# A change to a kernel

A Trainium2 kernel in raw Bass. Each change is traced through the code before it is run; then its result is given, and at the end why.

## The kernel

This version passes the check below. Parts that the changes do not touch are left out, as marked.

~~~python
from contextlib import ExitStack
import concourse.bass as bass
from concourse import mybir
F32 = mybir.dt.float32
F32R = mybir.dt.float32r
BF16 = mybir.dt.bfloat16
U32 = mybir.dt.uint32
ALU = mybir.AluOpType
ACT = mybir.ActivationFunctionType
AX = mybir.AxisListType
P = 128
BANK = 512
EPS = 1e-5
MASKED = -3.0e38
# ... lines 15 to 18 left out
        self.S = self.S_in + 1
# ... lines 20 to 22 left out
        self.NT = -(-self.S // P)
        self.T = [min(P, self.S - P * t) for t in range(self.NT)]
# ... lines 25 to 34 left out
class ExpertWeights:
# ... lines 36 to 45 left out
    def load(self, eng, name):
        sh, RC, C = self.sh, self.sh.RC, self.sh.RC + self.sh.NS
        router_w, wg_r, wu_r, wd_r, wg_s, wu_s, wd_s = self.sources
        def one(dst, src):
            eng.dma_start(dst, src).then_inc(self.loaded[name], 16)
# ... lines 51 to 62 left out
def attention_phase(nc, sem, sh, front, experts, h2_dram, x, tok_Wv, tok_bv, tok_Wo, tok_bo, decay_w,
                    wq, bq, wk, bk, wv, bv, wo, bo):
    S, D, NT, T, B = sh.S, sh.D, sh.NT, sh.T, sh.B
    BAND = P + sh.TAPS
    GROUPS, UNITS = 4, 7
# ... lines 68 to 70 left out
    ROWS = 3 * sh.HD
    with ExitStack() as ctx:
        def sb(name, shape, dt=F32):
            return ctx.enter_context(nc.sbuf_tensor(name, shape, dt))
        bank = [ctx.enter_context(nc.psum_tensor(f"bank{i}", [P, BANK], F32)) for i in range(8)]
        bank_max, bank_exp = bank[0:2], bank[2:4]
# ... lines 77 to 84 stand in the diff
        w_mix = [sb(f"w_mix_{s}", [P, 2, D], F32R) for s in ("hi", "lo")]
        w_q = [sb(f"w_q_{s}", [P, 2, D], F32R) for s in ("hi", "lo")]
        w_k = [sb(f"w_k_{s}", [P, 2, D], F32R) for s in ("hi", "lo")]
        w_v = [sb(f"w_v_{s}", [P, 2, D], F32R) for s in ("hi", "lo")]
        w_o = sb("w_o", [P, 2, D])
        bias_mix = sb("bias_mix", [P, D])
        bias_v = sb("bias_v", [P, D])
        bias_o = sb("bias_o", [P, D])
        bias_q = sb("bias_q", [P, 2])
        bias_k = sb("bias_k", [P, 2])
        x_in = [sb(f"x_in{p}", [P, NT, D]) for p in range(2)]
        q_flat, k_flat, mixed, *nT = front
# ... lines 97 to 119 left out
        rows_loaded = [[sem(f"rows_loaded{p}_{h}") for h in range(2)] for p in range(2)]
# ... lines 121 to 131 left out
        max_scores = sem("max_scores")
        max_taken = sem("max_taken")
        exp_scores = sem("exp_scores")
# ... lines 135 to 145 left out
        raw = {n: flat0[:, 512 * i:512 * (i + 1)].rearrange("p (k d) -> p k d", k=2)
               for i, n in enumerate(("wq", "wk", "wv", "tv", "to"))}
        perm = {n: flat1[:, 512 * i:512 * (i + 1)].rearrange("p (k d) -> p k d", k=2)
                for i, n in enumerate(("wq", "wk"))}
# ... lines 150 to 157 left out
        bias_row = {n: resid[0][0:1, i, :] for i, n in enumerate(("wq", "wk"))}
        bias_perm = {n: out_rows[0][0:1, i, :] for i, n in enumerate(("wq", "wk"))}
        one = resid[0][0:1, 2, 0:1]
# ... lines 161 to 165 left out
        with nc.Block() as block:
# ... lines 167 to 170 left out
            zeroed = sem("zeroed")
            idents = sem("idents")
# ... lines 173 to 202 left out
                eng.dma_start(toep, bass.AP(taps_dram.tensor, 0, [[1, P], [1, BAND]])).then_inc(toep_in, 16)
                eng.dma_start(w_o[:, :, :], chunked(wo)).then_inc(late_loaded, 16)
                eng.dma_start(bias_v[:, :], per_row(bv)).then_inc(late_loaded, 16)
                eng.dma_start(bias_o[:, :], per_row(bo)).then_inc(late_loaded, 16)
            @block.gpsimd
# ... lines 208 to 220 stand in the diff
                    eng.memset(val[p][:, :, :, :], 1.0)
                    eng.memset(k_rows[p][:, :, :].bitcast(F32), 1.0)
# ... lines 223 to 229 stand in the diff
                        last = eng.transpose(bank[j][:, i * P:(i + 1) * P],
                                             raw["to"][:, i, j * P:(j + 1) * P], ident[:, :])
                last.then_inc(toT_ps, 1)
                eng.wait_ge(toT_sb, 1)
                for j in range(2):
# ... lines 235 to 242 left out
                for i, n in enumerate(("wq", "wk")):
# ... lines 244 to 248 left out
            def _(eng):
                chain = [0]
                def link(ins):
                    chain[0] += 1
                    ins.then_inc(v_chain, 1)
                    eng.wait_ge(v_chain, chain[0])
                link(eng.memset(one, 1.0))
                eng.wait_ge(mix_loaded, MIX_LOADS)
                link(eng.tensor_reduce(decay_sum, decay_b, AX.X, ALU.add))
                link(eng.memset(bvb, 1.0))
                for k in range(2):
                    link(eng.tensor_scalar(bvb[:, k, :], bvb[:, k, :], bv_col[:, k:k + 1], decay_sum,
                                           ALU.mult, ALU.mult))
                eng.wait_ge(toT_ps, 1)
# ... lines 263 to 269 stand in the diff
                for j in range(2):
                    link(eng.tensor_copy(w_mix[0][:, j, :], bank[2 + j][:, 0:D]))
                    link(eng.tensor_tensor(w_mix[1][:, j, :], bank[2 + j][:, 0:D], w_mix[0][:, j, :].bitcast(F32),
                                           ALU.subtract))
                link(eng.tensor_tensor(bias_mix[:, :], bank[4][:, 0:D], bo_b, ALU.add))
                eng.wait_ge(qkv_loaded, QKV_LOADS)
                for n, scale in (("wq", sh.HD ** -0.5), ("wk", 1.0)):
                    for e in range(2):
                        for h in range(2):
                            for k in range(2):
                                dst = perm[n][:, k, 128 * e + 64 * h:128 * e + 64 * h + 64]
                                src = raw[n][:, k, 128 * h:128 * h + 128].rearrange("p (j e f) -> p j e f", j=4, e=2)
                                eng.tensor_scalar(dst.rearrange("p (f j) -> p j f", j=4), src[:, :, e, :],
                                                  scale, None, ALU.mult)
                            dst = bias_perm[n][:, 128 * e + 64 * h:128 * e + 64 * h + 64]
                            src = bias_row[n][:, 128 * h:128 * h + 128].rearrange("p (j e f) -> p j e f", j=4, e=2)
                            last = eng.tensor_scalar(dst.rearrange("p (f j) -> p j f", j=4), src[:, :, e, :],
                                                     scale, None, ALU.mult)
                link(last)
                eng.sem_inc(bias_set, 1)
                for full, (hi, lo) in ((perm["wq"], w_q), (perm["wk"], w_k), (raw["wv"], w_v)):
                    link(eng.tensor_copy(hi[:, :, :], full))
                    link(eng.tensor_tensor(lo[:, :, :], full, hi[:, :, :].bitcast(F32), ALU.subtract))
                eng.wait_ge(bias_ps, 1)
                eng.tensor_copy(bias_q[:, :], bank[5][:, 0:2])
                eng.tensor_copy(bias_k[:, :], bank[5][:, 2:4])
# ... lines 296 to 301 left out
        class Step:
            def __init__(self, b, i, first_dense):
                self.b, self.i, self.first = b, i, first_dense
                self.real = b + 2 * i if isinstance(i, int) else b
                self.mix = 0 <= self.real + 3 < B
                self.front = 0 <= self.real + 2 < B
                self.maxima = 0 <= self.real + 1 < B
                self.attend = 0 <= self.real < B
                self.finish = 0 <= self.real - 1 < B
                names = self.names(self.real)
                self.dense = {n: first_dense + k for k, n in enumerate(names)}
                self.after = first_dense + len(names)
            @staticmethod
            def names(b):
                mix, front, maxima, attend, finish = (0 <= b + d < B for d in (3, 2, 1, 0, -1))
                return (["hid0", "hid1"] * front + ["maxT1"] * attend + ["val0"] * maxima
                        + ["nT0", "nT1", "q0", "q1", "k0", "k1"] * front + ["maxT0"] * maxima
                        + ["out0", "out1"] * finish + ["conv0", "conv1"] * mix + ["val1"] * maxima)
            def at(self, stage_shift, per, c):
                return (self.b + stage_shift) * per + c + self.i * (2 * per)
            def turn(self, stage_shift, per=1, c=0):
                n = self.b + stage_shift
                return (n // 2) * per + c + self.i * per
# ... lines 325 to 327 left out
            def read_before(self, name):
                names = self.names(self.real - 1)
                return self.first - len(names) + names.index(name) + 1 + self.i * (2 * DENSE)
# ... lines 331 to 347 left out
        MAX_UNITS = [(0, (0, 1, 2, 3)), (1, (0, 1)), (1, (2, 3)), (2, (0,)), (2, (1,)), (2, (2,)), (2, (3,))]
        EXP_UNITS = [(0, (0,)), (0, (1,)), (0, (2,)), (0, (3,)), (1, (0, 1)), (1, (2, 3)), (2, (0, 1, 2, 3))]
        KEYS_OF = [P, 2 * P, S]
        with nc.Block() as block:
            @block.tensor
            def _(eng):
# ... lines 354 to 360 left out
                def split_product(out, pairs):
                    terms = [(a[i], m[j]) for a, m in pairs for i, j in ((0, 0), (0, 1), (1, 0))]
                    for n, (a, m) in enumerate(terms):
                        last = eng.matmul(out, a, m, start=(n == 0), stop=(n == len(terms) - 1),
                                          skip_group_check=True)
                    return last
                def split_rows(bank_, out, pairs, first):
                    terms = [(a[i], m[j]) for a, m in pairs for i, j in ((0, 0), (0, 1), (1, 0))]
                    for n, (a, m) in enumerate(terms):
                        last = eng.matmul(out, a, m, start=(first and n == 0), stop=(n == len(terms) - 1),
                                          skip_group_check=True)
                    return last
                def conv(st, j):
                    if j == 0:
                        eng.wait_ge(x_loaded[(st.b + 1) % 2], st.turn(3, 32, 32))
                    ps = open_bank(st, f"conv{j}")
                    xs = x_in[(st.b + 1) % 2]
                    for t in range(NT):
                        n = min(BAND, S - t * P)
                        kk = sh.T_in[t]
                        last = eng.matmul(ps[:, t * P:t * P + n], xs[0:kk, t, j * P:(j + 1) * P],
                                          band[0:kk, 0:n], start=(t == 0), stop=(t == NT - 1),
                                          skip_group_check=True)
                    close(last)
                def by_token(st, name, tiles, lhs, rhs):
                    ps = open_bank(st, name)
                    for n, t in enumerate(tiles):
                        tok = slice(t * P, t * P + T[t])
                        last = split_rows(ps, ps[0:T[t], n * D:(n + 1) * D],
# ... lines 390 to 392 left out
                def hid_rows(st, n):
                    if n == 0:
                        eng.wait_ge(dense_read, st.read_before("conv1"))
                    by_token(st, f"hid{n}", [(0, 1), (2,)][n], mixed, w_mix)
                def normed_T(st, j):
                    ps = open_bank(st, f"nT{j}")
                    if j == 0:
                        eng.wait_ge(normed_done, st.at(2, NT, NT))
                    for t in range(NT):
                        last = eng.transpose(ps[:, t * P:t * P + T[t]], normed[0:T[t], t, j * P:(j + 1) * P],
                                             ident[0:T[t], 0:T[t]])
                    close(last)
                def query_key(st, name, j, w):
                    ps = open_bank(st, f"{name}{j}")
                    if name == "q" and j == 0:
                        par, k = st.product("nT1")
                        eng.wait_ge(dense_read, k + 1)
                    src = nT[st.b % 2]
                    close(split_product(ps[:, 0:S], [([w[0][:, k, j * P:(j + 1) * P], w[1][:, k, j * P:(j + 1) * P]],
                                                      [src[0][:, k, :], src[1][:, k, :]]) for k in range(2)]))
                def values(st, n):
                    by_token(st, f"val{n}", [(0, 1), (2,)][n], nT[(st.b + 1) % 2], w_v)
                def out_rows_(st, n):
                    if n == 0:
                        eng.wait_ge(attn_done, st.at(-1, 2, 2))
                    ps = open_bank(st, f"out{n}")
                    for m, t in enumerate([(0, 1), (2,)][n]):
                        for k in range(2):
                            last = eng.matmul(ps[0:T[t], m * D:(m + 1) * D], attnT[:, k, t * P:t * P + T[t]],
                                              w_o[:, k, :], start=(m == 0 and k == 0), stop=(k == 1),
                                              skip_group_check=True)
                    close(last)
                def max_T(st, half, shift):
                    ps = open_bank(st, f"maxT{half}")
                    eng.wait_ge(max_taken, st.at(shift, GROUPS * UNITS, 2 * UNITS * (half + 1)))
                    for t in range(NT):
# ... lines 429 to 478 stand in the diff
                        eng.wait_ge(odd_kept if e else even_kept, st.at(shift, 2, g // 2))
                    eng.wait_ge(probs_masked, st.at(shift, GROUPS * NT, g * NT + t + 1))
                    kk = T[t]
                    for j in range(4):
                        last = eng.matmul(bank_pv[e][32 * j:32 * j + 32, t * P:S],
                                          val[par][0:kk, t, 4 * (g // 2) + j, 32 * e:32 * e + 32],
                                          probs[g % 2][0:kk, j, OFF[t]:OFF[t] + CUT[t]],
                                          start=(t == 0), stop=(t == NT - 1),
                                          tile_position=(0, 32 * j), skip_group_check=True)
                    if t == NT - 1:
                        last.then_inc(pv_done, 1)
# ... lines 490 to 522 stand in the diff
                def take_hi(st, name, dst, rows=P, bias=None):
                    par, k = st.product(name)
                    eng.wait_ge(dense_done, k + 1)
                    src = bank_dense[par][0:rows, 0:S]
                    if bias is None:
                        ins = eng.activation(dst, src, ACT.Copy)
                    else:
# ... lines 530 to 536 stand in the diff
                    eng.activation(sum_of[e][:, :], bank_pv[e][:, 0:S], ACT.Copy, scale=strip_half[:, 1 - e:2 - e])
                    eng.activation(attn_of[e][:, :], bank_pv[e][:, 0:S], ACT.Copy, scale=strip_half[:, e:e + 1])\
                        .then_inc(odd_kept if e else even_kept, 1)
                def exps(st, g, u):
                    n = g * UNITS + u
                    if u == 0 and not (isinstance(st.i, int) and st.b == 0 and g < 2):
                        eng.wait_ge(pv_done, st.at(0, GROUPS, g - 1))
                    eng.wait_ge(exp_scores, st.at(0, GROUPS * UNITS, n + 1))
                    t, heads = EXP_UNITS[u]
                    w = CUT[t]
                    first = heads[0]
                    eng.activation(probs[g % 2][0:T[t], first:first + len(heads), OFF[t]:OFF[t] + w],
                                   bank_exp[n % 2][0:T[t], 0:len(heads) * w].rearrange("k (m w) -> k m w", w=w),
                                   ACT.Exp).then_inc(exp_done, 1)
                def step(st):
                    for n in range(GROUPS * UNITS):
# ... lines 553 to 579 stand in the diff
                HALF_1_AT, HALF_0_AT = (10, 11, 12, 14, 15), (22, 23, 25, 26, 27)
                HI = ["maxT1", "nT0", "nT1", "q0", "q1", "k0", "k1", "maxT0", "conv0", "conv1"]
                def take_lo(st, name, dst, hi, rows=P, bias=None):
                    par, k = st.product(name)
                    eng.wait_ge(dense_hi, st.hi_at + [m for m in HI if m in st.dense].index(name) + 1)
                    src = bank_dense[par][0:rows, 0:S]
                    if bias is None:
                        ins = eng.tensor_tensor(dst, src, hi.bitcast(F32), ALU.subtract)
                    else:
                        ins = eng.scalar_tensor_tensor(out=dst, in0=src, scalar=bias, in1=hi.bitcast(F32),
                                                       op0=ALU.add, op1=ALU.subtract)
                    ins.then_inc(dense_read, 1)
                def maxima(st, g, u):
                    n = g * UNITS + u
                    eng.wait_ge(max_scores, st.at(1, GROUPS * UNITS, n + 1))
                    t, heads = MAX_UNITS[u]
                    hf, e = g // 2, g % 2
                    w = KEYS_OF[t]
                    src = bank_max[n % 2][0:T[t], 0:len(heads) * w].rearrange("q (m w) -> q m w", w=w)
                    first = 4 * e + heads[0]
                    dst = neg_max[0:T[t], t, hf, first:first + len(heads)]
                    eng.tensor_reduce(dst, src, AX.X, ALU.max, negate=True).then_inc(max_taken, 1)
                def hid_out(st, n):
                    par, k = st.product(f"hid{n}")
                    if n == 0 and not (isinstance(st.i, int) and st.b < 0):
                        eng.wait_ge(resid_done, st.at(0, NT, NT))
                    eng.wait_ge(dense_done, k + 1)
                    for m, t in enumerate([(0, 1), (2,)][n]):
                        last = eng.tensor_tensor(hid[st.b % 2][0:T[t], t, :], bank_dense[par][0:T[t], m * D:(m + 1) * D],
                                                 bias_mix[0:T[t], :], ALU.add)
                    last.then_inc(dense_read, 1)
# ... lines 611 to 618 left out
                def norm(st):
                    eng.wait_ge(rstd_done, st.at(2, 1, 1))
                    for t in range(NT):
                        eng.tensor_scalar(normed[0:T[t], t, :], hid[st.b % 2][0:T[t], t, :],
                                          moments[0:T[t], t, 0:1], rstd[0:T[t], t:t + 1],
                                          ALU.subtract, ALU.mult).then_inc(normed_done, 1)
                def values(st, n):
                    par, k = st.product(f"val{n}")
                    eng.wait_ge(dense_done, k + 1)
                    for m, t in enumerate([(0, 1), (2,)][n]):
                        dst = val[(st.b + 1) % 2][0:T[t], t, :, :].rearrange("k a (q f) -> k a q f", q=4)[:, :, 0::3, :]
                        src = bank_dense[par][0:T[t], m * D:(m + 1) * D].rearrange("k (a e f) -> k a e f", e=2, f=16)
                        b = bias_v[0:T[t], :].rearrange("k (a e f) -> k a e f", e=2, f=16)
                        last = eng.tensor_tensor(dst, src, b, ALU.add)
                    last.then_inc(dense_read, 1)
                def out_sum(st, n):
                    if n == 0:
                        eng.wait_ge(resid_done, st.at(-1, NT, NT))
                        if not (isinstance(st.i, int) and st.b - 1 < 2):
                            eng.wait_ge(stored[(st.b - 1) % 2], st.turn(-3, 32, 32))
                    par, k = st.product(f"out{n}")
                    eng.wait_ge(dense_done, k + 1)
                    for m, t in enumerate([(0, 1), (2,)][n]):
# ... lines 642 to 645 left out
                def gather_sums(st, half, shift, piece):
                    if piece == 0:
                        wait_alone(eng, joined, st.at(shift, 2, half + 1), passed_dve)
                        eng.stream_shuffle(sums[:, :], sums_swapped[:, :], [(i + 16) % 32 for i in range(32)])\
                            .then_inc(sums_ready, 1)
                    else:
                        if piece == 1:
                            eng.wait_ge(sums_ready, st.at(shift, 2, half + 1))
                        cols = slice((piece - 1) * (S // 4), piece * (S // 4))
                        eng.reciprocal(recip[:, cols], sums[:, cols]).then_inc(recip_done, 1)
                def step(st):
                    for n in range(GROUPS * UNITS):
# ... lines 658 to 683 stand in the diff
                        if st.attend and n in HALF_0_AT:
                            gather_sums(st, 0, 0, HALF_0_AT.index(n))
                        if st.finish and n in (21, 22):
                            out_sum(st, n - 21)
                        if st.mix and n in (24, 25):
                            j = n - 24
                            take_lo(st, f"conv{j}", mixed[1][:, j, :], mixed[0][:, j, :])
# ... lines 691 to 698 left out
            def _(eng):
                def mask(st, g, t):
                    last_unit = (4, 6, 7)[t]
                    wait_alone(eng, exp_done, st.at(0, GROUPS * UNITS, g * UNITS + last_unit), passed_pool)
                    d = T[t]
                    blk = probs[g % 2][0:d, :, OFF[t]:OFF[t] + d]
                    eng.affine_select(out=blk, in_=blk, compare_op=ALU.is_ge, fill=0.0, base=0,
                                      pattern=[[0, 4], [1, d]], channel_multiplier=-1).then_inc(probs_masked, 1)
# ... lines 707 to 711 left out
                def normalise(st, half, shift):
                    if shift == 0:
                        if st.finish:
# ... lines 715 to 718 left out
                    eng.wait_ge(joined, st.at(shift, 2, half + 1))
                    eng.wait_ge(recip_done, st.at(shift, 8, 4 * half + 4))
                    eng.tensor_tensor(attnT[:, half, :], attn_raw[:, :], recip[:, :], ALU.mult).then_inc(attn_done, 1)
                def join(st, half, shift):
                    if not (isinstance(st.i, int) and st.b + shift == 0 and half == 0):
                        eng.wait_ge(sums_ready, st.at(shift, 2, half))
                        eng.wait_ge(attn_done, st.at(shift, 2, half))
                    eng.wait_ge(even_kept, st.at(shift, 2, half + 1))
                    eng.wait_ge(odd_kept, st.at(shift, 2, half + 1))
# ... lines 728 to 730 left out
                def residual(st):
                    par = (st.b + 1) % 2
                    eng.wait_ge(dense_read, st.read_before("hid1"))
                    if st.finish:
# ... lines 735 to 739 left out
                def step(st):
                    if st.front:
# ... lines 742 to 758 left out
            def _(eng):
# ... lines 760 to 773 left out
                def rows(st, half):
# ... lines 775 to 778 left out
                    if st.attend:
                        eng.wait_ge(exp_done, st.at(0, GROUPS * UNITS, 2 * UNITS * (half + 1)))
                    for flat, dst, order in ((q_flat, q_rows, (0, 0, 1)), (k_flat, k_rows, (0, 1, 0))):
                        for c in range(2):
                            for n, part in enumerate(order):
                                eng.dma_start(dst[par][64 * c + 16 * n:64 * c + 16 * n + 16, 4 * half:4 * half + 4, :]
                                              .bitcast(F32),
                                              flat[part][64 * half:64 * half + 64, c, :].bitcast(F32)
                                              ).then_inc(rows_loaded[par][half], 16)
                    for c in range(2):
                        at, slots = 64 * c + ROWS, slice(4 * half, 4 * half + 4)
                        eng.dma_start(q_rows[par][at:at + 2, slots, :].bitcast(F32),
                                      q_rows[par][at + 2:at + 4, slots, :].bitcast(F32)
                                      ).then_inc(rows_loaded[par][half], 16)
                def max_rows(st, half, shift):
# ... lines 794 to 796 left out
                    for c in range(2):
                        for part in range(2):
                            row_ = 64 * c + ROWS + part
                            eng.dma_start(q_rows[par][row_:row_ + 1, 4 * half:4 * half + 4, :].bitcast(F32),
                                          maxT[part][4 * c:4 * c + 4, half, :].bitcast(F32)).then_inc(max_loaded[par][half], 16)
                def load_experts(st):
                    for h in range(2):
                        eng.wait_ge(rows_loaded[st.b % 2][h], st.turn(0, 224, 224))
# ... lines 805 to 834 left out
def expert_phase(nc, sem, sh, experts, h2_dram, out):
    S, D, NT, T, B, E = sh.S, sh.D, sh.NT, sh.T, sh.B, sh.E
# ... lines 837 to 841 left out
    with ExitStack() as ctx:
        def sb(name, shape, dt=F32):
            return ctx.enter_context(nc.sbuf_tensor(name, shape, dt))
        bank = [ctx.enter_context(nc.psum_tensor(f"ebank{i}", [P, BANK], F32)) for i in range(8)]
        bank_gate, bank_up, bank_y, bank_prep = bank[0:2], bank[2:4], bank[4:6], bank[6:8]
        ident = sb("e_ident", [P, P])
# ... lines 848 to 860 left out
        nT = [[sb(f"e_normedT{p}_{s}", [P, 2, S], F32R) for s in ("hi", "lo")] for p in range(2)]
# ... lines 862 to 916 left out
        class Step:
# ... lines 918 to 926 left out
            def turn(self, shift, per, c=0):
                return ((self.n + shift) // 2) * per + c + self.i * per
# ... lines 929 to 946 left out
        with nc.Block() as block:
            @block.tensor
            def _(eng):
                eng.wait_ge(e_consts, 1)
                def split3(out, pairs, first):
                    terms = [(a[i], m[j]) for a, m in pairs for i, j in ((0, 0), (0, 1), (1, 0))]
                    for n, (a, m) in enumerate(terms):
                        last = eng.matmul(out, a, m, start=(first and n == 0), stop=(n == len(terms) - 1),
                                          skip_group_check=True)
# ... lines 956 to 959 left out
                def normed_T(st):
                    for j in range(2):
                        open_prep(st, j)
                        if j == 0:
                            eng.wait_ge(e_normed_done, st.at(1, NT, NT))
                        for t in range(NT):
                            last = eng.transpose(bank_prep[j][:, t * P:t * P + T[t]],
                                                 normed[0:T[t], t, j * P:(j + 1) * P], ident[0:T[t], 0:T[t]])
                        last.then_inc(prep_done, 1)
                def router(st):
# ... lines 970 to 973 left out
                    for t in range(NT):
                        tok = slice(t * P, t * P + T[t])
                        for k in range(2):
# ... lines 977 to 979 left out
                            last = eng.matmul(bank_prep[0][0:T[t], 2 * E * t:2 * E * t + E], src[1][:, k, tok],
                                              w_router[:, k, 0, :], start=False, stop=(k == 1),
                                              skip_group_check=True)
# ... lines 983 to 1035 left out
            def _(eng):
# ... lines 1037 to 1052 left out
                def keep_h2(st):
                    par = (st.n + 1) % 2
                    eng.wait_ge(h2_loaded[par], st.turn(1, 32, 32))
                    if not st.early(1):
                        eng.wait_ge(y_stored[par], st.turn(-1, 32, 32))
# ... lines 1058 to 1087 left out
            def _(eng):
# ... lines 1089 to 1101 left out
                def norm_stats(st):
                    par = (st.n + 1) % 2
                    eng.wait_ge(h2_loaded[par], st.turn(1, 32, 32))
# ... lines 1105 to 1109 left out
                def norm(st):
                    eng.wait_ge(e_rstd_done, st.at(1, 1, 1))
                    for t in range(NT):
                        eng.tensor_scalar(normed[0:T[t], t, :], h2[(st.n + 1) % 2][0:T[t], t, :],
                                          moments[0:T[t], t, 0:1], rstd[0:T[t], t:t + 1],
                                          ALU.subtract, ALU.mult).then_inc(e_normed_done, 1)
                def routing(st, part):
                    count = [0]
                    def link(ins):
                        ins.then_inc(route, 1)
                        count[0] += 1
                        wait_alone(eng, route, st.at(1, ROUTE, part[1] + count[0]), passed_dve)
# ... lines 1122 to 1159 left out
                def result(st):
                    eng.wait_ge(h2_kept, st.at(-1, 1, 1))
                    eng.wait_ge(down_done, st.at(-1, C, C))
                    rows = y_rows[(st.n - 1) % 2]
                    for b, tiles in enumerate(TILES):
                        for m, t in enumerate(tiles):
                            ins = eng.tensor_tensor(rows[0:T[t], t, :], bank_y[b][0:T[t], m * D:(m + 1) * D],
# ... lines 1167 to 1173 left out
                def step(st):
                    for c in range(C):
# ... lines 1176 to 1185 left out
                        if st.prep:
# ... lines 1187 to 1190 left out
                            if c == 3:
                                for j in range(2):
                                    eng.wait_ge(nT_hi_done, st.at(1, 2, j + 1))
                                    dst = nT[(st.n + 1) % 2]
# ... lines 1195 to 1206 left out
            def _(eng):
                eng.memset(ident[:, :], 0.0).then_inc(e_zeroed, 1)
                eng.wait_ge(e_zeroed, 1)
                eng.affine_select(out=ident[:, :], in_=ident[:, :], compare_op=ALU.not_equal, fill=1.0,
                                  base=0, pattern=[[-1, P]], channel_multiplier=1)
# ... lines 1212 to 1221 left out
                def weigh(st, c):
                    eng.wait_ge(lo_done, st.at(0, C, c - 1))
                    wait_alone(eng, hidden_done, st.at(0, C, c + 1), passed_pool)
                    if c == sh.NS:
                        eng.wait_ge(comb_loaded[st.n % 2], st.turn(0, 32, 32))
# ... lines 1227 to 1236 left out
            def _(eng):
# ... lines 1238 to 1241 left out
                def step(st):
# ... lines 1243 to 1245 left out
                    if st.finish:
                        n = st.n - 1 + 2 * st.i
                        rows = y_rows[(st.n - 1) % 2]
                        wait_alone(eng, y_read, st.at(-1, 1, 1), passed_sp)
                        eng.dma_start(out[n, 0:FULL, :].rearrange("(t p) d -> p t d", p=P),
                                      rows[:, 0:NT - 1, :]).then_inc(y_stored[(st.n - 1) % 2], 16)
                        eng.dma_start(out[n, FULL:, :], rows[0:T[-1], NT - 1, :])\
                            .then_inc(y_stored[(st.n - 1) % 2], 16)
                    if st.prep:
# ... lines 1255 to 1261 left out
                        wait_alone(eng, comb_stored[par], st.turn(1, 16, 16), passed_sp)
# ... lines 1263 to 1271 left out
def audio_tower(nc, x, tok_Wv, tok_bv, tok_Wo, tok_bo, decay_w, wq, bq, wk, bk, wv, bv, wo, bo,
# ... lines 1273 to 1275 left out
    with ExitStack() as ctx:
        def sem(name):
            return ctx.enter_context(nc.semaphore(name))
        def sb(name, shape, dt=F32):
            return ctx.enter_context(nc.sbuf_tensor(name, shape, dt))
        with ExitStack() as first_use:
            front = [[first_use.enter_context(nc.sbuf_tensor(f"{name}_{part}", [P, 2, sh.S], F32R))
                      for part in ("hi", "lo")] for name in ("q_flat", "k_flat", "mixed", "normedT0", "normedT1")]
        experts = ExpertWeights(sh, sb, sem, router_w, wg_r, wu_r, wd_r, wg_s, wu_s, wd_s)
        attention_phase(nc, sem, sh, front, experts, h2_dram, x, tok_Wv, tok_bv, tok_Wo, tok_bo, decay_w,
# ... lines 1286 to 1306 left out
~~~

## The check

Each version is built for the chip and then run in the instruction-level simulator with its race detector on. The run must end, and the outputs must be finite and agree with the reference within bounds. A version can fail by a data race, a semaphore race, a deadlock, NaN or inf, wrong values, a read of memory that it has not written, or a refusal by the build. The simulator fills memory that was never written with NaN and refuses most reads of bytes that still belong to an earlier tile. The race detector takes semaphore waits and drains, with what follows from them, as order. Queue order serves between TensorE's matmuls and transposes, except in the row-tile case below; on another engine it does not order a compute instruction's write after an earlier compute instruction's read, whatever the distance. It also counts as data races, when nothing orders them, two engines on one PSUM bank and 32-partition quadrant, reads included; two matmuls from different row tiles of one tiling mode into one bank and quadrant; and two Pool instructions in which different Q7 cores both read or both write the same 16 partitions, the cores being counted from each operand's start partition. A wait on an engine's compute instruction covers its earlier compute instructions. Most reads of SBUF or PSUM bytes last written under another tensor's name are refused, padding included.

## Change 1, to the kernel above

~~~diff
--- before.py
+++ after.py
@@ -77,8 +77,8 @@
         bank_pv = bank[4:6]
         bank_dense = bank[6:8]
         ident = sb("ident", [P, P])
-        ident_bf = sb("ident_bf", [P, P], BF16)
-        causal = sb("causal", [P, 4, P], BF16)
+        own_row = sb("own_row", [P, 2, P], BF16)
+        causal = sb("causal", [P, 2, 4, P], BF16)
         band = sb("band", [P, BAND])
         strip_half = sb("strip_half", [P, 2])
         minus_half = sb("minus_half", [P, NT])
@@ -208,13 +208,22 @@
             def _(eng):
                 eng.memset(row, 0.0).then_inc(row_set, 1)
                 eng.memset(ident[:, :], 0.0).then_inc(zeroed, 1)
-                eng.memset(causal[:, :, :], 0.0).then_inc(zeroed, 1)
-                eng.wait_ge(zeroed, 2)
+                eng.memset(causal[:, :, :, :], 0.0).then_inc(zeroed, 1)
+                eng.memset(own_row[:, :, :], 0.0).then_inc(zeroed, 1)
+                eng.wait_ge(zeroed, 3)
                 eng.affine_select(out=ident[:, :], in_=ident[:, :], compare_op=ALU.not_equal, fill=1.0,
                                   base=0, pattern=[[-1, P]], channel_multiplier=1).then_inc(idents, 1)
-                eng.affine_select(out=causal[:, :, :], in_=causal[:, :, :], compare_op=ALU.is_ge,
-                                  fill=MASKED, base=0, pattern=[[0, 4], [-1, P]],
-                                  channel_multiplier=1).then_inc(idents, 1)
+                for c in range(2):
+                    rows = slice(64 * c, 64 * c + 64)
+                    eng.wait_ge(idents, 1 + 4 * c)
+                    for h in range(2):
+                        eng.affine_select(out=own_row[rows, h, :], in_=own_row[rows, h, :],
+                                          compare_op=ALU.not_equal, fill=1.0, base=64 * h, pattern=[[-1, P]],
+                                          channel_multiplier=1).then_inc(idents, 1)
+                        eng.affine_select(out=causal[rows, h, :, :], in_=causal[rows, h, :, :],
+                                          compare_op=ALU.is_ge, fill=MASKED, base=64 * h,
+                                          pattern=[[0, 4], [-1, P]], channel_multiplier=1).then_inc(idents, 1)
+                eng.wait_ge(idents, 9)
                 eng.memset(minus_half[:, :], -0.5)
                 eng.memset(moments[:, :, :], 1.0)
                 for p in range(2):
@@ -223,7 +232,7 @@
                     eng.memset(q_rows[p][:, :, :].bitcast(F32), 0.0)
             @block.tensor
             def _(eng):
-                eng.wait_ge(idents, 2)
+                eng.wait_ge(idents, 9)
                 eng.wait_ge(mix_loaded, MIX_LOADS)
                 for i in range(2):
                     for j in range(2):
@@ -263,7 +272,6 @@
                 eng.tensor_copy(toT[:, 0, :], bank[0][:, 0:D])
                 link(eng.tensor_copy(toT[:, 1, :], bank[1][:, 0:D]))
                 eng.sem_inc(toT_sb, 1)
-                link(eng.tensor_copy(ident_bf[:, :], ident[:, :]))
                 link(eng.tensor_reduce(strip_half[:, :], ident[:, :].rearrange("p (j e f) -> p e j f", j=4, e=2),
                                        AX.XY, ALU.add))
                 eng.wait_ge(mix_ps, 1)
@@ -429,50 +437,65 @@
                         last = eng.transpose(ps[0:8, t * P:t * P + T[t]], neg_max[0:T[t], t, half, :],
                                              ident[0:T[t], 0:T[t]])
                     close(last)
-                def scores_for_max(st, g, u):
+                def open_max(st, g, u):
                     n = g * UNITS + u
-                    par = n % 2
                     if u == 0 and g % 2 == 0:
                         eng.wait_ge(rows_loaded[(st.b + 1) % 2][g // 2], st.turn(1, 224, 224))
                     if not (st.b + 1 == 0 and isinstance(st.i, int) and n < 2):
                         eng.wait_ge(max_taken, st.at(1, GROUPS * UNITS, n - 1))
-                    ps = bank_max[par]
+                def scores_for_max(st, g, u, m):
+                    ps = bank_max[(g * UNITS + u) % 2]
                     t, heads = MAX_UNITS[u]
                     q, k = q_rows[(st.b + 1) % 2], k_rows[(st.b + 1) % 2]
                     w = KEYS_OF[t]
-                    c = g % 2
-                    for m, j in enumerate(heads):
-                        slot = 4 * (g // 2) + j
-                        eng.matmul(ps[0:T[t], m * w:(m + 1) * w],
-                                   q[64 * c:64 * c + 64, slot, t * P:t * P + T[t]],
-                                   k[64 * c:64 * c + 64, slot, 0:w], start=(m == 0), stop=False,
-                                   skip_group_check=True)
-                    d = T[t]
-                    dst = ps[0:d, 0:len(heads) * w].rearrange("q (m w) -> q m w", w=w)[:, :, t * P:t * P + d]
-                    eng.matmul(dst, ident_bf[0:d, 0:d], causal[0:d, 0:len(heads), 0:d], start=False, stop=True,
-                               skip_group_check=True).then_inc(max_scores, 1)
-                def scores_for_exp(st, g, u):
+                    rows, slot = slice(64 * (g % 2), 64 * (g % 2) + 64), 4 * (g // 2) + heads[m]
+                    eng.matmul(ps[0:T[t], m * w:(m + 1) * w], q[rows, slot, t * P:t * P + T[t]],
+                               k[rows, slot, 0:w], start=(m == 0), stop=False, skip_group_check=True)
+                def hide_later_keys(g, u):
+                    ps = bank_max[(g * UNITS + u) % 2]
+                    t, heads = MAX_UNITS[u]
+                    w, d, m = KEYS_OF[t], T[t], len(heads)
+                    rows = slice(64 * (g % 2), 64 * (g % 2) + 64)
+                    for h in range(2):
+                        part, first = min(64, d - 64 * h), 64 * h
+                        dst = ps[0:d, 0:m * w].rearrange("q (m w) -> q m w", w=w)[:, :, t * P + first:t * P + d]
+                        group = slice(rows.start, rows.start + part)
+                        last = eng.matmul(dst, own_row[group, h, 0:d], causal[group, h, 0:m, first:d],
+                                          start=False, stop=(h == 1), skip_group_check=True)
+                    last.then_inc(max_scores, 1)
+                def open_exp(st, g, u):
                     n = g * UNITS + u
-                    par = n % 2
                     if u == 0 and g % 2 == 0:
                         eng.wait_ge(max_loaded[st.b % 2][g // 2], st.turn(0, 64, 64))
                     if not (st.b == 0 and isinstance(st.i, int) and n < 2):
                         eng.wait_ge(exp_done, st.at(0, GROUPS * UNITS, n - 1))
-                    ps = bank_exp[par]
+                def scores_for_exp(st, g, u, m):
+                    ps = bank_exp[(g * UNITS + u) % 2]
                     t, heads = EXP_UNITS[u]
                     q, k = q_rows[st.b % 2], k_rows[st.b % 2]
                     w = CUT[t]
-                    c = g % 2
-                    for m, j in enumerate(heads):
-                        slot = 4 * (g // 2) + j
-                        last = eng.matmul(ps[0:T[t], m * w:(m + 1) * w],
-                                          k[64 * c:64 * c + 64, slot, t * P:t * P + T[t]],
-                                          q[64 * c:64 * c + 64, slot, t * P:S],
-                                          start=(m == 0), stop=(m == len(heads) - 1), skip_group_check=True)
-                    last.then_inc(exp_scores, 1)
+                    c, slot = 1 - g % 2, 4 * (g // 2) + heads[m]
+                    last = eng.matmul(ps[0:T[t], m * w:(m + 1) * w],
+                                      k[64 * c:64 * c + 64, slot, t * P:t * P + T[t]],
+                                      q[64 * c:64 * c + 64, slot, t * P:S],
+                                      start=(m == 0), stop=(m == len(heads) - 1), skip_group_check=True)
+                    if m == len(heads) - 1:
+                        last.then_inc(exp_scores, 1)
+                def scores(st, g, u):
+                    if st.maxima:
+                        open_max(st, g, u)
+                    if st.attend:
+                        open_exp(st, g, u)
+                    for m in range(4):
+                        if st.maxima and m < len(MAX_UNITS[u][1]):
+                            scores_for_max(st, g, u, m)
+                        if st.attend and m < len(EXP_UNITS[u][1]):
+                            scores_for_exp(st, g, u, m)
+                    if st.maxima:
+                        hide_later_keys(g, u)
                 def products_with_values(st, g, shift, t):
                     par = (st.b + shift) % 2
-                    e = g % 2
+                    e = 1 - g % 2
                     if g == 0 and t == 0:
                         eng.wait_ge(dense_read, st.read_before("val1"))
                     if t == 0 and not (st.b == 0 and isinstance(st.i, int) and g < 2):
@@ -490,33 +513,39 @@
                 def step(st):
                     for n in range(GROUPS * UNITS):
                         g, u = divmod(n, UNITS)
-                        if st.maxima:
-                            scores_for_max(st, g, u)
-                        if st.attend:
-                            scores_for_exp(st, g, u)
-                        if st.front and n in (0, 1):
-                            hid_rows(st, n)
-                        if n == 3 and st.attend:
+                        scores(st, g, u)
+                        if n == 1 and st.front:
+                            hid_rows(st, 0)
+                            hid_rows(st, 1)
+                        if u == 4:
+                            for t in range(NT):
+                                if g == 0 and st.finish:
+                                    products_with_values(st, 3, -1, t)
+                                if g > 0 and st.attend:
+                                    products_with_values(st, g - 1, 0, t)
+                        if n == 5 and st.attend:
                             max_T(st, 1, 0)
-                        if 2 <= u < 2 + NT:
-                            if g == 0 and st.finish:
-                                products_with_values(st, 3, -1, u - 2)
-                            if g > 0 and st.attend:
-                                products_with_values(st, g - 1, 0, u - 2)
-                        if st.maxima and n in (5, 26):
-                            values(st, (5, 26).index(n))
-                        if st.front and n in (7, 8):
-                            normed_T(st, n - 7)
-                        if st.front and n in (10, 12):
-                            query_key(st, "q", (n - 10) // 2, w_q)
-                        if st.front and n in (14, 15):
-                            query_key(st, "k", n - 14, w_k)
+                        if n == 5 and st.maxima:
+                            values(st, 0)
+                        if n == 8 and st.front:
+                            normed_T(st, 0)
+                            normed_T(st, 1)
+                        if n == 10 and st.front:
+                            query_key(st, "q", 0, w_q)
+                            query_key(st, "q", 1, w_q)
+                        if n == 13 and st.front:
+                            query_key(st, "k", 0, w_k)
+                            query_key(st, "k", 1, w_k)
                         if n == 16 and st.maxima:
                             max_T(st, 0, 1)
-                        if st.finish and n in (20, 21):
-                            out_rows_(st, n - 20)
-                        if st.mix and n in (23, 24):
-                            conv(st, n - 23)
+                        if n == 20 and st.finish:
+                            out_rows_(st, 0)
+                            out_rows_(st, 1)
+                        if n == 23 and st.mix:
+                            conv(st, 0)
+                            conv(st, 1)
+                        if n == 26 and st.maxima:
+                            values(st, 1)
                 run_steps(eng, step)
             @block.scalar
             def _(eng):
@@ -530,7 +559,7 @@
                         ins = eng.activation(dst, src, ACT.Identity, bias=bias)
                     ins.then_inc(dense_hi, 1)
                 def keep(st, g, shift):
-                    half, e = divmod(g, 2)
+                    half, e = g // 2, 1 - g % 2
                     if not (isinstance(st.i, int) and st.b + shift == 0 and half == 0):
                         eng.wait_ge(joined, st.at(shift, 2, half))
                     eng.wait_ge(pv_done, st.at(shift, GROUPS, g + 1))
@@ -553,27 +582,29 @@
                         g, u = divmod(n, UNITS)
                         if st.attend:
                             exps(st, g, u)
-                        if n == 3 and st.attend:
+                        if n == 5 and st.attend:
                             take_hi(st, "maxT1", maxT[0][0:8, 1, :], 8)
-                        if st.front and n in (7, 8):
-                            take_hi(st, f"nT{n - 7}", nT[st.b % 2][0][:, n - 7, :])
                         if n == 5 and st.finish:
                             keep(st, 3, -1)
+                        if st.front and n == 8:
+                            for j in range(2):
+                                take_hi(st, f"nT{j}", nT[st.b % 2][0][:, j, :])
+                        if st.front and n == 10:
+                            if not (isinstance(st.i, int) and st.b == -2):
+                                for h in range(2):
+                                    eng.wait_ge(rows_loaded[(st.b + 1) % 2][h], st.turn(1, 224, 224))
+                            for j in range(2):
+                                take_hi(st, f"q{j}", q_flat[0][:, j, :], bias=bias_q[:, j:j + 1])
                         if n in (12, 19, 26) and st.attend:
                             keep(st, (12, 19, 26).index(n), 0)
-                        if st.front and n in (10, 12):
-                            if n == 10:
-                                if not (isinstance(st.i, int) and st.b == -2):
-                                    for h in range(2):
-                                        eng.wait_ge(rows_loaded[(st.b + 1) % 2][h], st.turn(1, 224, 224))
-                            j = (n - 10) // 2
-                            take_hi(st, f"q{j}", q_flat[0][:, j, :], bias=bias_q[:, j:j + 1])
-                        if st.front and n in (14, 15):
-                            take_hi(st, f"k{n - 14}", k_flat[0][:, n - 14, :], bias=bias_k[:, n - 14:n - 13])
+                        if st.front and n == 13:
+                            for j in range(2):
+                                take_hi(st, f"k{j}", k_flat[0][:, j, :], bias=bias_k[:, j:j + 1])
                         if n == 16 and st.maxima:
                             take_hi(st, "maxT0", maxT[0][0:8, 0, :], 8)
-                        if st.mix and n in (23, 24):
-                            take_hi(st, f"conv{n - 23}", mixed[0][:, n - 23, :])
+                        if st.mix and n == 23:
+                            for j in range(2):
+                                take_hi(st, f"conv{j}", mixed[0][:, j, :])
                 run_steps(eng, step)
             @block.vector
             def _(eng):
@@ -658,26 +689,26 @@
                         g, u = divmod(n, UNITS)
                         if st.maxima:
                             maxima(st, g, u)
-                        if st.front and n in (1, 2):
-                            hid_out(st, n - 1)
-                            if n == 2:
+                        if st.front and n in (2, 3):
+                            hid_out(st, n - 2)
+                            if n == 3:
                                 norm_stats(st)
-                        if n == 4 and st.attend:
+                        if n == 5 and st.front:
+                            norm(st)
+                        if n == 6 and st.attend:
                             take_lo(st, "maxT1", maxT[1][0:8, 1, :], maxT[0][0:8, 1, :], 8)
-                        if n == 4 and st.front:
-                            norm(st)
                         if st.finish and n in HALF_1_AT:
                             gather_sums(st, 1, -1, HALF_1_AT.index(n))
-                        if st.maxima and n in (6, 27):
-                            values(st, (6, 27).index(n))
-                        if st.front and n in (8, 9):
-                            j = n - 8
+                        if st.maxima and n in (7, 27):
+                            values(st, (7, 27).index(n))
+                        if st.front and n in (9, 10):
+                            j = n - 9
                             take_lo(st, f"nT{j}", nT[st.b % 2][1][:, j, :], nT[st.b % 2][0][:, j, :])
-                        if st.front and n in (11, 13):
-                            j = (n - 11) // 2
+                        if st.front and n in (11, 12):
+                            j = n - 11
                             take_lo(st, f"q{j}", q_flat[1][:, j, :], q_flat[0][:, j, :], bias=bias_q[:, j:j + 1])
-                        if st.front and n in (15, 16):
-                            j = n - 15
+                        if st.front and n in (14, 15):
+                            j = n - 14
                             take_lo(st, f"k{j}", k_flat[1][:, j, :], k_flat[0][:, j, :], bias=bias_k[:, j:j + 1])
                         if n == 17 and st.maxima:
                             take_lo(st, "maxT0", maxT[1][0:8, 0, :], maxT[0][0:8, 0, :], 8)
~~~

### Trace

1. Hunks in order.
 - Buffers: `ident_bf` goes, `own_row` [P,2,P] BF16 comes, `causal` becomes [P,2,4,P].
 - Pool setup: three memsets on `zeroed`, nine selects on `idents`.
 - TensorE setup waits `idents` 9; the VectorE copy to `ident_bf` goes.
 - TensorE: scores interleave max and exp heads; the mask becomes two 64-row matmuls; exp and value products use `1 - g % 2`; products move to u == 4; dense products are paired.
 - ScalarE: `keep` uses `1 - g % 2`; the takes move.
 - VectorE: hid 2,3; norm 5; maxT1 6; val0 7; nT 9,10; q 11,12; k 14,15.

2. Space. The old pair took 256 + 1024 bytes per partition, the new pair takes 512 + 2048. Growth is 1280 bytes. The total rests on unprinted shapes.

3. Pool setup. `wait_ge(zeroed, 3)` needs all three memsets. The `ident` select brings `idents` to 1; c = 0 waits 1 and adds four; c = 1 waits `1 + 4 * c` = 5 and adds four; the last wait is 9. Every wait equals the number issued so far, so no other increment can meet it. Do differing Q7 cores share partitions? The c = 1 operands start at 64, unlike the 128-row memsets and `ident` select. Those are covered by `zeroed` 3 and `idents` 5, and the full memsets that follow by `idents` 9. Between c = 0 and c = 1 the partitions differ.

4. Who else read the removed copy? Its printed reader was the old mask matmul. `strip_half` reads `ident` after VectorE waited `toT_ps`, which TensorE raises after `idents` 9. The removed `link` guarded only the copy, and `chain` counts dynamically.

5. Mask values. For rows 64c+r the select tests 64h + r - i, if the channel index counts from the operand's first partition. The Trainium skill does not say how it counts; the code is written for that reading. Then `own_row[64c+r, h, 64h+r]` = 1 and `causal[64c+r, h, :, col]` is MASKED where col > 64h+r. The h = 0 matmul covers queries 0..63 over columns 0..d-1, h = 1 covers queries 64.. over columns 64..d-1. Later queries mask no column below 64. Zero times -3e38 is finite. Values agree with the old mask.

6. Can `part` be zero or less? NT is 3 from the unit tables, and `min(64, d - 64 * h)` fails for T[2] <= 64. The line that sets S_in is left out. The reciprocal covers 4*(S//4) columns, so S is a multiple of 4 in passing code, which does not settle T[2]. At S = 376, for instance, T[2] = 120 and parts are 64 and 56. This remains an open dependency, not a shown fault.

7. Row tiles. Within a max unit, all scores and both mask matmuls start at row 64*(g%2); the old mask started at row 0 for both. Exp uses rows 64*(1-g%2) into `bank_exp`, a different bank from `bank_max`. At n = 7 the row tile flips on bank 1; `open_max` waits `max_taken` 6, so unit 5 was consumed. `open_exp` waits `exp_done` 6 likewise. The PSUM page's row-tile conflict, which the Trainium skill describes for one bank and quadrant, is closed.

8. Accumulation. Only m = 0 has start; it clears bits over the quadrants of all T[t] outputs, later heads overwrite disjoint columns, and the masks add where bits are set. The `max_scores` increment is on h = 1, the last one. Exp increments only on its last head.

9. Parity swap. Group 0 exps now use c = 1, its products `val` 32..63 and `bank_pv[1]`, and `keep` has e = 1, incrementing `odd_kept`. Group 1 gets e = 0. Each half still gives each semaphore one increment. Product g = 2 (e = 1) waits `odd_kept` for half 0, from keep(0); g = 3 waits `even_kept`, from keep(1). `join` waits both. Max results stay indexed `4 * e` with e = g % 2, and a half's `max_loaded` 64 covers both c before either exp group. Heads, maxima and values agree.

10. Dense order. TensorE issues hid0 hid1, maxT1, val0, nT0 nT1, q0 q1, k0 k1, maxT0, out0 out1, conv0 conv1, val1. This equals `names`. ScalarE takes maxT1 5, nT 8, q 10, k 13, maxT0 16, conv 23, equal to `HI`.

11. Does a pair block TensorE for ever? The body of `open_bank` is left out; two banks mean product k needs k-2 read. At 5, maxT1 and val0 need hid0, hid1, read at VectorE slots 2, 3. At 8: slots 6, 7. At 10: q1 and the explicit nT1 wait need slot 10, whose `maxima` needs max unit 10, issued before q0. At 13: slots 11, 12. At 16: slot 14. At 20: 15, 17. At 23: 21, 22. At 26: 24. Next step at 1: 25, 27. All are reachable.

12. VectorE slot 10 now runs `gather_sums(1,-1,0)` before the nT1 take, so TensorE at 10 depends on `joined`. That join needs keep(3,-1) at ScalarE 5, fed by products at TensorE 4. Exp unit 10 is already scored, so Pool may pass mask(1,0), which needs `exp_done` 11, but not mask(1,1), which needs 13. The Pool step's order is left out. The printed waits contain no cycle.

13. Both opens now precede max scores. Exp unit n-2 is needed at n; ScalarE at 8 waits nT from TensorE 8, and at 10 waits q from TensorE 10, neither needing a later exp. exps at 14 needs the product of g = 0, issued at TensorE 11; at 21 needs that of 18; at 7 needs that of 4.

14. Data reuse. val0 is written at VectorE 7 into `val[(b+1)%2]`, the buffer products (3,-1) read at TensorE 4. `dense_done` of val0 is issued at 5, after those products, and covers them. `neg_max` half 1 is rewritten from 14, after the maxT1 take at 6. Q-row DMAs wait for `exp_done` of both groups of the half, so swapping them changes nothing.

15. No printed line yields a failure. The riskiest new accesses are the mask matmuls on 64-row groups; one row group per unit and `open_max`'s `max_taken` wait close the bank hazard, and `wait_ge(idents, 9)` closes the first read. Residual risk lies in T[2], in channel counting, and in the unseen Pool order behind `joined`. The forecast is a pass.

Verdict before the run: it passes the check (chance of passing: 77 in 100).

### Result

The version passed the check. It also gave the right result on a Trainium2 chip.

## Why change 1 passed

A near version failed with a data race:

~~~text
RaceCondition: Serialization hazard (Pool instruction with Q7 core 4 reading SBUF partitions 64-79 then Pool instruction with Q7 core 0 reading SBUF partitions 64-79): the earlier instruction is Pool instruction #10 and engine Pool is only synchronized with Pool instructions through #8 when the current instruction issues; two Q7 cores both reading, or both writing, the same 16 SBUF partitions at the same time can corrupt data and hang the Pool engine (seen on trn2 hardware). Make the Pool engine wait for the earlier instruction's completion before it issues the current one.
Earlier instruction:
[cut]
~~~

From that version to this one:

~~~diff
--- before.py
+++ after.py
@@ -216,4 +216,5 @@
                 for c in range(2):
                     rows = slice(64 * c, 64 * c + 64)
+                    eng.wait_ge(idents, 1 + 4 * c)
                     for h in range(2):
                         eng.affine_select(out=own_row[rows, h, :], in_=own_row[rows, h, :],
@@ -223,4 +224,5 @@
                                           compare_op=ALU.is_ge, fill=MASKED, base=64 * h,
                                           pattern=[[0, 4], [-1, P]], channel_multiplier=1).then_inc(idents, 1)
+                eng.wait_ge(idents, 9)
                 eng.memset(minus_half[:, :], -0.5)
                 eng.memset(moments[:, :, :], 1.0)
@@ -692,5 +694,7 @@
                             if n == 3:
                                 norm_stats(st)
-                        if n == 4 and st.attend:
+                        if n == 5 and st.front:
+                            norm(st)
+                        if n == 6 and st.attend:
                             take_lo(st, "maxT1", maxT[1][0:8, 1, :], maxT[0][0:8, 1, :], 8)
                         if st.finish and n in HALF_1_AT:
~~~

The place most easily broken is the new Pool setup. Q7 cores are counted from an operand's start partition. The `ident` select starts at partition 0, so core 4 reads 64-79. The first c = 1 select has `rows = slice(64, 128)`, so core 0 reads the same 64-79. The message states the rule: two cores both reading, or both writing, the same 16 partitions need a completion wait between the instructions.

`eng.wait_ge(idents, 1 + 4 * c)` supplies it. At c = 1 it waits for 5, which is the `ident` select plus the four c = 0 selects. At c = 0 it waits for 1, though those selects already use the same cores as `ident`. Afterwards `eng.wait_ge(idents, 9)` covers the return from start 64 to the full-height memsets.

The near version lacked both waits. Its message reports core 4, then core 0, reading 64-79, with Pool synchronized only through #8. The likely pair is the `ident` select and the first c = 1 `own_row` select, since the c = 0 selects reach only cores 0 to 3. The missing final wait would leave a similar write-write pair with the memsets (not run). The near version also differs in the VectorE `norm` and maxT1 lines, which this message does not concern.

The trace in hindsight. The forecast was right. Step 3 decided it: waits of 1, 5 and 9 equal the increments issued, and it names the start-64 operands against the 128-row ones. It did not spell out that core 0 would meet core 4 on 64-79, but it cited the lines that close that pair.

Step 5 guessed that the select's channel index counts from the operand's first partition. Step 6 depended on the left-out line that sets S_in; the pass settles that the mask parts work at the test's shape. Steps 11 and 12 rested on the left-out `open_bank` body and Pool step order; the completed run settles the hang doubt. Step 2's total was unprinted, and the build found room.

To carry over. When a Pool setup is split into partition groups, count the Q7 cores from each operand's start partition and check for a completion wait wherever the start changes, both into the group and back to full-height instructions.
